# A change to a kernel

A Trainium2 kernel in raw Bass. Each change is traced through the code before it is run; then its result is given, and at the end why.

## The inputs

From the reference program:

~~~python
kernel_name = 'mk_vit_tower_cls_d2_tok_img1024_r4_108501'
~~~

The reference program's inputs, by name, type and shape:

~~~text
x: float32 [8, 1, 512, 256]
cls_tok: float32 [1, 1, 256]
L0_tok_w_qkv: float32 [768, 256]
L0_tok_b_qkv: float32 [768]
L0_tok_w_out: float32 [256, 256]
L0_tok_b_out: float32 [256]
L0_attn_W_alpha_w: float32 [256, 256]
L0_attn_W_alpha_b: float32 [256]
L0_attn_W_B_w: float32 [256, 256]
L0_attn_W_B_b: float32 [256]
L0_attn_W_C_w: float32 [256, 256]
L0_attn_W_C_b: float32 [256]
L0_attn_D_param: float32 [256]
L0_attn_ln_w: float32 [256]
L0_attn_ln_b: float32 [256]
L0_ffn_w1: float32 [1024, 256]
L0_ffn_conv_w: float32 [1024, 1, 3]
L0_ffn_conv_b: float32 [1024]
L0_ffn_w2: float32 [256, 1024]
L1_attn_W_in: float32 [1024, 256]
L1_attn_conv_w: float32 [512, 1, 4]
L1_attn_conv_b: float32 [512]
L1_attn_A_log: float32 [512, 16]
L1_attn_W_dt: float32 [512, 64]
L1_attn_b_dt: float32 [512]
L1_attn_W_B: float32 [16, 256]
L1_attn_W_C: float32 [16, 256]
L1_attn_W_out: float32 [256, 512]
L1_ffn_w_gate: float32 [1024, 256]
L1_ffn_w_up: float32 [1024, 256]
L1_ffn_w_down: float32 [256, 1024]
~~~

## The kernel

This version passes the check below. Parts that the changes do not touch are left out, as marked.

~~~python
from contextlib import ExitStack
import numpy as np
import concourse.bass as bass
from concourse import mybir
F32 = mybir.dt.float32
BF16 = mybir.dt.bfloat16
ALU = mybir.AluOpType
ACT = mybir.ActivationFunctionType
AX_X = mybir.AxisListType.X
RADD = bass.bass_isa.ReduceOp.add
B, S, D = 8, 512, 256
T = S + 1
P = 128
KT = D // P
H, HD = 16, 16
# ... lines 16 to 20 left out
DI, NS, DTR = 512, 16, 64
DT = DI // P
PAIR = 2
# ... lines 24 to 29 left out
BANK = 512
# ... lines 31 to 52 left out
def plan_fills():
    order = []
    def each(*names):
        for p in range(PAIR):
            order.extend((n, p) for n in names)
# ... lines 58 to 64 left out
        order.extend((n, p) for n in ("q0", "q1", "k0", "k1", "v0", "v1"))
    ln(0)
    each("a0", "a1", "u0", "u1")
    each("c0", "c1")
    ln(2)
    quantiser(0)
    each(*[f"f{c}" for c in range(HT)])
# ... lines 72 to 81 stand in the diff
    each(*GU_ORDER)
    quantiser(3)
    each("y0", "y1")
# ... lines 85 to 91 stand in the diff
LAG_ST, LAG_PV = 6, 10
M_TILE = 1
STEPS = HEADS + LAG_PV
O_STEP = LAG_PV + H + 3
TAIL_DVE = 2
# ... lines 97 to 109 left out
UNITS = {k: i for i, k in enumerate(plan_units())}
def build(nc, x, w, scratch, out):
    with ExitStack() as ctx:
        def sb(name, shape, dt=F32):
            return ctx.enter_context(nc.sbuf_tensor(name, shape, dt))
        signals = []
        def signal(name):
            signals.append(ctx.enter_context(nc.semaphore(name)))
            return signals[-1]
# ... lines 119 to 124 left out
        wx = sb("wx", [P, KT, DI]); wz = sb("wz", [P, KT, DI])
        wdt = sb("wdt", [DTR, DI])
# ... lines 127 to 130 left out
        sel = sb("sel", [96, 32], BF16)
        ones96 = sb("ones96", [96, P], BF16)
        bc0 = sb("bc0", [96, PAIR, 32], BF16)
        first = sb("first", [P, PAIR, 32])
        b0 = sb("b0", [P, PAIR, NS, DT])
        bxc0 = sb("bxc0", [P, PAIR, NS]); s0 = sb("s0", [P, PAIR])
        ident = sb("ident", [P, P])
        mean_w = sb("mean_w", [P, P])
        eps = sb("eps", [P, 1]); eps_sq = sb("eps_sq", [P, 1])
# ... lines 140 to 142 left out
        hres = sb("hres", [P, PAIR, KT, T])
# ... lines 144 to 147 left out
        bcp = sb("bcp", [96, PAIR, T + 1], BF16)
        big = sb("big", [P, 2 * (2 * HT * T + 16)])
# ... lines 150 to 164 left out
        def big_un(p):
            o = p * 2 * W8
            return big[:, o:o + KT * T].rearrange("p (c t) -> p c t", c=KT)
        def big_sq(p):
            o = p * 2 * W8 + KT * T
            return big[:, o:o + KT * T].rearrange("p (c t) -> p c t", c=KT)
        def big4(p, n):
            o = p * 2 * W8 + 2 * KT * T + n * DT * T
            return big[:, o:o + DT * T].rearrange("p (c t) -> p c t", c=DT)
        def mid2(p, n):
            o = p * 4 * DT * T + n * KT * T
            return mid[:, o:o + KT * T].rearrange("p (c t) -> p c t", c=KT)
        def mid1(p, n):
            o = p * 4 * DT * T + n * T
            return mid[:, o:o + T]
        def mid4(p, n):
            o = p * 4 * DT * T + n * DT * T
            return mid[:, o:o + DT * T].rearrange("p (c t) -> p c t", c=DT)
# ... lines 183 to 197 left out
        psum = ctx.enter_context(nc.psum_tensor("psum", [P, 8 * BANK], F32))
        def slot(name, p, rows=P):
            s, _ = FILLS[name, p]
            o = s * 2 * BANK + BANK - SPLIT
            return psum[0:rows, o:o + T]
# ... lines 203 to 217 left out
        c_psum = psum[:, 6 * BANK:7 * BANK]
# ... lines 219 to 223 left out
        pe_done, act_done, dve_done, pool_done = (
            ctx.enter_context(nc.semaphore(f"{n}_done")) for n in ("pe", "act", "dve", "pool"))
# ... lines 226 to 233 left out
        full = [signal(f"slot{k}_full") for k in range(4)]
# ... lines 235 to 241 left out
        unit_free = signal("unit_free")
# ... lines 243 to 252 left out
        cls_ready = signal("cls_ready")
        ln_centered = signal("ln_centered")
        ln_squared = signal("ln_squared")
        ln_rstd = signal("ln_rstd")
        ln_normed = signal("ln_normed")
# ... lines 258 to 262 left out
        h1_ready = signal("h1_ready")
# ... lines 264 to 279 left out
        h_ready = signal("h_ready")
        m_tap0 = signal("m_tap0")
# ... lines 282 to 287 stand in the diff
        sp_round = signal("sp_round")
        sp_sum = signal("sp_sum")
        dt_ready = signal("dt_ready")
        dtx_ready = signal("dtx_ready")
        b_spread = signal("b_spread")
        c_spread = signal("c_spread")
        bc_first = signal("bc_first")
        first_full = signal("first_full")
        first_copied = signal("first_copied")
        first_state = signal("first_state")
        decay = signal("decay")
        c_copied = signal("c_copied")
        b_used = signal("b_used")
        b_copied = signal("b_copied")
        b_pool = signal("b_pool")
        tail_pool = signal("tail_pool")
        tail_dve = signal("tail_dve")
        y_tail = signal("y_tail")
        scanned = signal("scanned")
        hc_ready = signal("hc_ready")
        y_summed = signal("y_summed")
        gated = signal("gated")
        h3_ready = signal("h3_ready")
# ... lines 311 to 317 left out
        plain = [(wq, "wq"), (wk, "wk"), (wv, "wv"), (wo, "wo"), (wa, "wa"), (wB, "wB"), (wC, "wC"), (wx, "wx"),
                 (wz, "wz"), (wbc, "wbc"), (wout, "wout")]
        n_plain = len(plain) + 3
        def col(name, k=0):
            return vec[:, VEC[name] + k:VEC[name] + k + 1]
        def q_of(q, p):
# ... lines 324 to 329 stand in the diff
            return PAIR * sum(Q_STEPS[:q]) + p * Q_STEPS[q] + n
        def q_inverse(q, p):
            return q_step(q, p, 4 if q == 3 else 2)
        readers = {}
        for p in range(PAIR):
            for c, name in enumerate(("q0", "q1", "k0", "k1")):
# ... lines 336 to 342 stand in the diff
                readers[f"S{q}", p] = (rows_copied, 2 * q_of(q, p))
            for c in range(2):
                readers[f"v{c}", p] = (v_ready, 2 * p + c + 1)
                readers[f"a{c}", p] = (alpha_ready, 2 * p + c + 1)
                readers[f"u{c}", p] = (u_ready, 2 * p + c + 1)
                readers[f"c{c}", p] = (h1_part, 2 * p + c + 1)
                readers[f"g{c}", p] = (res_scaled, 2 * p + c + 1)
                readers[f"y{c}", p] = (res_scaled, 2 * PAIR + 2 * p + c + 1)
                readers[f"w{c}", p] = (h3_ready, 2 * p + c + 1)
            for c in range(HT):
                readers[f"f{c}", p] = (f_copied if c in POOL_F else f_dve, tile_count(POOL_F, p, c))
                readers[f"G{c}", p] = (g_copied if c in POOL_G else g_dve, tile_count(POOL_G, p, c))
# ... lines 355 to 364 stand in the diff
        block = ctx.enter_context(nc.Block())
        @block.sync
        def _(sp):
# ... lines 368 to 434 left out
        def _(pe):
# ... lines 436 to 438 left out
            with pe.Fori(0, TURNS) as i:
                pe.wait_ge(turn_start, i + 1)
                pe.nop(nofuse=True)
                def slot_free(name, p):
                    s, n = FILLS[name, p]
                    if n:
                        sig, k = readers[in_slot[s, n - 1]]
                        pe.wait_ge(sig, k)
                def fill(name, p, products, rows=P):
                    slot_free(name, p)
                    o = slot(name, p, rows)
                    for a, b in ((0, SPLIT), (SPLIT, T)):
                        for n, (lhs, rhs) in enumerate(products):
# ... lines 452 to 473 stand in the diff
                        slot_free(f"T{q}", p)
                        for c, (t0, n) in enumerate(CHUNKS):
                            mm = nc.tensor.transpose(chunk(f"T{q}", p, c)[0:n, :], mid1(p, 6)[:, t0:t0 + n], ident[:, :])
                        mm.then_inc(full[FILLS[f"T{q}", p][0]], 1)
                def token_rows(q):
                    for p in range(PAIR):
                        for name, which, step in (("I", 2, q_inverse(q, p)), ("S", 3, q_step(q, p, Q_STEPS[q]))):
                            pe.wait_ge(q_scale, step)
# ... lines 482 to 516 left out
                    nc.tensor.matmul(unit(("S", h, t)), q_stack[0:ROWS_MAX, h % H, t * P:(t + 1) * P],
                                                  k_stack[0:ROWS_MAX, h % H, :], start=True, stop=True).then_inc(
                                                      unit_full, 1)
# ... lines 520 to 529 left out
                def values(g, t):
                    if t == 0:
                        pe.wait_ge(probs_ready, 2 * HG * (g + 1))
                        if g:
                            pe.wait_ge(o_copied, g)
                    for j in range(HG):
                        mm = nc.tensor.matmul(pv_bank[32 * j:32 * j + 32, :], vaug[:, g // NG, t, HG * (g % NG) + j],
                                              probs[:, g % 2, j, t], start=(t == 0), stop=(t == QT - 1))
                    if t == QT - 1:
                        mm.then_inc(pv_done, 1)
                def project(p, c):
                    pe.wait_ge(o_normed, NG * (p + 1))
                    unit_ready(("O", p, c))
                    for g in range(NG):
                        mm = nc.tensor.matmul(unit(("O", p, c)), wo[:, g, c * P:(c + 1) * P], onorm[:, g],
                                              start=(g == 0), stop=(g == NG - 1))
                    mm.then_inc(unit_full, 1)
# ... lines 547 to 580 left out
                for p in range(PAIR):
                    pe.wait_ge(q_ready, q_of(0, p))
                    for c in range(HT):
                        fill(f"f{c}", p, [(w1[:, k, c * P:(c + 1) * P], mid_bf(p, 1, 2)[:, k]) for k in range(KT)])
                token_maxima(1)
                token_rows(1)
                for p in range(PAIR):
                    pe.wait_ge(q_ready, q_of(1, p))
# ... lines 589 to 611 stand in the diff
                def spread_b(k):
                    if k:
                        pe.wait_ge(b_copied, k)
                    spread_row(k, k % NS, b_psum).then_inc(b_spread, 1)
# ... lines 616 to 648 stand in the diff
                    else:
# ... lines 650 to 663 stand in the diff
                    pe.wait_ge(q_ready, q_of(2, p))
                    for name in GU_ORDER:
                        wt, c = (wg if name[0] == "G" else wu), int(name[1])
                        fill(name, p, [(wt[:, k, c * P:(c + 1) * P], mid_bf(p, 1, 2)[:, k]) for k in range(KT)])
# ... lines 668 to 677 left out
        def _(act):
            def run(o, a, func, **kw):
                return nc.scalar.activation(o, a, func, **kw)
            def load_ln_exp():
                nc.scalar.preload_act_table_set("natural_log_exp_and_others")
            act.wait_ge(weights_in, 16 * n_plain)
            act.wait_ge(setup_dve, 1)
            run(aneg[:, :], vec[:, VEC["alog"]:VEC["alog"] + DT * NS], ACT.Exp).then_inc(setup_act, 1)
            act.wait_ge(setup_dve, SETUP_DVE)
            with act.Fori(0, TURNS) as i:
                act.wait_ge(turn_start, i + 1)
                act.nop(nofuse=True)
                def copy_rows(q):
                    for p in range(PAIR):
# ... lines 692 to 714 stand in the diff
                    for c, name in enumerate(("q0", "q1", "k0", "k1")):
                        wait_full(act, name, p)
                        run(parts[p][:, 0, c], flat_slot(name, p), ACT.Identity,
                            bias=col("bq" if c < 2 else "bk", c % 2)).then_inc(qk_high, 1)
# ... lines 719 to 725 left out
                for s in range(LAG_ST, STEPS + 2):
                    h = s - LAG_ST
                    r, k = divmod(s - LAG_PV - HG + 1, HG)
                    for u in range(2):
                        v = 2 * h + u
                        if h < HEADS:
# ... lines 732 to 736 left out
                            run(probs[:, h // HG % 2, h % HG, 2 * u:2 * u + 2], st_unit(v), ACT.Exp,
                                               scale=HD ** -0.5).then_inc(probs_ready, 1)
# ... lines 739 to 770 left out
                for s in range(PAIR * HT + 5):
# ... lines 772 to 776 left out
                    if 0 <= p < PAIR:
                        act.wait_ge(f_pool if c in POOL_F else f_dve, tile_count(POOL_F, p, c))
                        run(big8(p, 1)[:, c], big8(p, 0)[:, c], ACT.Identity, bias=col("cb", c),
                                     scale=col("cw", 3 * c + 1)).then_inc(f_mid, 1)
                    p, c = divmod(s - 5, HT)
                    if 0 <= p < PAIR:
                        act.wait_ge(f_tap2, HT * p + c + 1)
                        run(big8(p, 1)[:, c], big8(p, 1)[:, c], ACT.Silu).then_inc(f_silu, 1)
# ... lines 785 to 827 stand in the diff
                    act.wait_ge(b_used, k + 1)
# ... lines 829 to 834 stand in the diff
                            j = DT * k + c
                            if j >= 2:
                                act.wait_ge(scanned, j - 1)
                            run(a_psum(j), mid4(p, 2)[:, c, 1:T], ACT.Exp,
                                         scale=aneg[:, c * NS + n:c * NS + n + 1]).then_inc(decay, 1)
                            if c == 1:
                                if k >= 2:
                                    act.wait_ge(hc_ready, k - 1)
                                act.wait_ge(c_spread, k + 1)
# ... lines 844 to 850 stand in the diff
                    p, c = divmod(s, HT)
                    if s < PAIR * HT and c in POOL_G:
                        wait_full(act, f"G{c}", p)
                        run(big8(p, 0)[:, c], slot(f"G{c}", p), ACT.Copy).then_inc(g_copied, 1)
# ... lines 855 to 863 left out
        def _(dve):
            V = nc.vector
            def affine2(o, a, s1, s2, op0, op1=ALU.bypass):
                return V.tensor_scalar(o, a, s1, s2, op0, op1)
            def over_channels(row, tiles=KT):
                return row.unsqueeze(1).broadcast_to([P, tiles, T])
# ... lines 870 to 899 left out
            for (t, _), raw in zip(raw_w, raws):
                affine2(t[:, :, :].rearrange("p k c -> p (k c)"), raw, -1.0, None, ALU.max).then_inc(setup_dve, 1)
            done += len(raws)
            dve.wait_ge(setup_act, 1)
            affine2(aneg[:, :], aneg[:, :], -1.0, None, ALU.mult).then_inc(setup_dve, 1)
            assert done + 1 == SETUP_DVE
            dve.wait_ge(weights_in, 16 * n_plain)
            dve.wait_ge(setup_dve, SETUP_DVE)
# ... lines 908 to 913 stand in the diff
                        wait_full(dve, f"mean{q}", p)
# ... lines 915 to 926 stand in the diff
                                    apply_absolute_value=True).then_inc(absmax_part, 1)
                def scales(q, p):
                    wait_full(dve, f"T{q}", p)
                    m, step, inv, scale, up = (tok[:, p, k] for k in range(5))
                    n_full = len(CHUNKS) - 1
                    V.tensor_reduce(m[:, 0:n_full], chunk(f"T{q}", p, slice(0, n_full)), AX_X, ALU.max).then_inc(
                        token_max, 1)
                    V.tensor_reduce(m[0:1, n_full:], chunk(f"T{q}", p, n_full)[0:1, :], AX_X, ALU.max).then_inc(
                        token_max, 1)
                    dve.wait_ge(token_max, 2 * q_of(q, p))
                    n = 0
                    def next_step(ins):
                        nonlocal n
                        ins.then_inc(q_scale, 1)
                        n += 1
                        dve.wait_ge(q_scale, q_step(q, p, n))
                    if q == 3:
                        next_step(V.tensor_tensor(m, m, up, ALU.mult))
                    next_step(affine2(step, m, 1e-5, 1.0 / QMAX, ALU.max, ALU.mult))
                    next_step(V.reciprocal(inv, step))
                    if q == 3:
                        next_step(V.tensor_tensor(inv, inv, up, ALU.mult))
                    assert q_step(q, p, n) == q_inverse(q, p)
                    if q == 2:
                        next_step(affine2(up, step, wscale[:, 3:4], None, ALU.mult))
                    k = (0, 1, 2, 4)[q]
                    next_step(affine2(scale, step, wscale[:, k:k + 1], None, ALU.mult))
                    assert n == Q_STEPS[q]
# ... lines 955 to 1003 left out
                    V.tensor_reduce(negmax[:, h // HG % 2, k:k + 1], unit(("S", h, t)), AX_X, ALU.max,
                                    negate=True).then_inc(unit_free, 1)
# ... lines 1006 to 1060 left out
                for s in range(PAIR * HT + 4):
# ... lines 1062 to 1067 left out
                    if 0 <= p < PAIR:
                        hd, acc = big8(p, 0)[:, c], big8(p, 1)[:, c]
# ... lines 1070 to 1073 left out
                    if 0 <= p < PAIR:
                        hd, acc = big8(p, 0)[:, c], big8(p, 1)[:, c]
# ... lines 1076 to 1083 left out
                absmax(1, 1, big8(1, 1))
                for p in range(PAIR):
                    scales(1, p)
                for p in range(PAIR):
# ... lines 1088 to 1094 stand in the diff
                    V.tensor_copy(dst, ps).then_inc(bc_split, 1)
                    dve.wait_ge(bc_split, 6 * p + 1)
                    V.tensor_tensor(r1, ps, dst, ALU.subtract).then_inc(bc_split, 1)
                    dve.wait_ge(bc_split, 6 * p + 2)
                    V.tensor_copy(dst[32:64], r1[32:64]).then_inc(bc_split, 1)
                    V.tensor_copy(dst[64:96], r1[64:96]).then_inc(bc_split, 1)
                    dve.wait_ge(bc_split, 6 * p + 4)
# ... lines 1102 to 1131 stand in the diff
                        dve.wait_ge(hc_ready, k - 2)
                    m = b_dve(k)
# ... lines 1134 to 1139 stand in the diff
                    k = PAIR * NS - 1
                    dve.wait_ge(c_copied, k + 1)
                    dve.wait_ge(y_summed, k - 1)
# ... lines 1143 to 1171 stand in the diff
                        gate(p - 1)
                    dve.wait_ge(b_used, k + 1)
                    for c in range(DT):
                        dve.wait_ge(decay, DT * k + c + 1)
                        if c == b_dve(k):
# ... lines 1177 to 1193 stand in the diff
                    p, c = divmod(s, HT)
                    if s < PAIR * HT and c not in POOL_G:
                        dve.wait_ge(rows_copied, 2 * q_of(2, p))
                        wait_full(dve, f"G{c}", p)
                        V.tensor_tensor(big8(p, 0)[:, c], slot(f"G{c}", p), mid1(p, 9), ALU.mult).then_inc(g_dve, 1)
# ... lines 1199 to 1217 left out
        def _(pool):
            G = nc.gpsimd
# ... lines 1220 to 1231 left out
            with pool.Fori(0, TURNS) as i:
# ... lines 1233 to 1250 left out
                for p in range(PAIR):
                    pool.wait_ge(rows_copied, 2 * q_of(0, p))
                    for c in POOL_F:
                        pool.wait_ge(f_copied, tile_count(POOL_F, p, c))
                        G.tensor_tensor(big8(p, 0)[:, c], big8(p, 0)[:, c], mid1(p, 9), ALU.mult).then_inc(f_pool, 1)
                for p in range(PAIR):
                    pool.wait_ge(rows_copied, 2 * q_of(1, p) - 1)
                    G.tensor_tensor(
                        big8(p, 0)[:, DVE_TILES:], big8(p, 1)[:, DVE_TILES:],
                        mid1(p, 8).unsqueeze(1).broadcast_to([P, HT - DVE_TILES, T]), ALU.mult).then_inc(pool_scaled, 1)
                for p in range(PAIR):
# ... lines 1262 to 1271 stand in the diff
                def spread_pool(k):
                    m = b_dve(k)
                    if k >= 3:
                        pool.wait_ge(hc_ready, k - 2)
# ... lines 1276 to 1284 stand in the diff
                    if k >= 2:
                        pool.wait_ge(y_summed, k - 1)
                    G.tensor_tensor(st(1, k), st(0, k), c_row(k).unsqueeze(1).broadcast_to([P, DT, S]), ALU.mult).then_inc(
# ... lines 1288 to 1359 left out
~~~

## The check

Each version is built for the chip and then run in the instruction-level simulator with its race detector on. The run must end, and the outputs must be finite and agree with the reference within bounds. A version can fail by a data race, a semaphore race, a deadlock, NaN or inf, wrong values, a read of memory that it has not written, or a refusal by the build. The simulator fills memory that was never written with NaN and refuses most reads of bytes that still belong to an earlier tile.

## Change 1, to the kernel above

~~~diff
--- before.py
+++ after.py
@@ -72,10 +72,21 @@
     quantiser(1)
     each("g0", "g1")
     ln(3)
-    each(*[f"d{c}" for c in range(DT)])
-    each("bc")
-    each(*[f"x{c}" for c in range(DT)])
-    each(*[f"z{c}" for c in range(DT)])
+    def tiles(name, p):
+        order.extend((f"{name}{c}", p) for c in range(DT))
+    tiles("d", 0)
+    tiles("x", 0)
+    order.extend((("bc", 0), ("bc", 1)))
+    tiles("d", 1)
+    tiles("x", 1)
+    order.append(("first", 0))
+    tiles("z", 0)
+    for c in range(DT):
+        while len(order) % 4 != c % 2:
+            order.append(None)
+        order.append((f"z{c}", 1))
+    while len(order) % 4 != 2:
+        order.append(None)
     each("w0", "w1")
     ln(4)
     quantiser(2)
@@ -85,7 +96,8 @@
     return order
 FILLS = {}
 for _i, _f in enumerate(plan_fills()):
-    FILLS[_f] = (_i % 4, _i // 4)
+    if _f:
+        FILLS[_f] = (_i % 4, sum(1 for _s, _ in FILLS.values() if _s == _i % 4))
 NFILL = [sum(1 for s, _ in FILLS.values() if s == k) for k in range(4)]
 NGRP = PAIR * NG
 HEADS = PAIR * H
@@ -282,6 +294,7 @@
         m_tap = signal("m_tap")
         m_silu = signal("m_silu")
         z_silu = signal("z_silu")
+        z_raw = signal("z_raw")
         bc_split = signal("bc_split")
         sp_pre = signal("sp_pre")
         sp_act = signal("sp_act")
@@ -324,6 +337,8 @@
             return q * PAIR + p + 1
         def ln_of(q, p):
             return q_of(max(q - 1, 0), p)
+        def rstd_step(n, p, step):
+            return 2 * PAIR * n + (2 * p + step if n == 4 else PAIR * step + p) + 1
         numbers = [sig.num for sig in signals]
         signal_range = range(min(numbers), max(numbers) + 1)
         def q_step(q, p, n):
@@ -336,7 +351,7 @@
                 readers[name, p] = (qk_rest, 3 * (4 * p + c) + 1)
             for q in (0, 2, 3, 4):
                 readers[f"mean{q}", p] = (ln_centered, ln_of(q, p))
-                readers[f"var{q}", p] = (ln_rstd, 2 * PAIR * max(q, 1) + p + 1)
+                readers[f"var{q}", p] = (ln_rstd, rstd_step(max(q, 1), p, 0))
             for q in range(4):
                 readers[f"T{q}", p] = (token_max, 2 * q_of(q, p))
                 readers[f"I{q}", p] = (rows_copied, 2 * q_of(q, p) - 1)
@@ -355,10 +370,15 @@
                 readers[f"U{c}", p] = (prod, HT * p + c + 1)
             for c in range(DT):
                 readers[f"x{c}", p] = (m_tap, 3 * (DT * p + c) + 3)
-                readers[f"z{c}", p] = (z_silu, DT * p + c + 1)
+                readers[f"z{c}", p] = (z_raw, c + 1) if p else (z_silu, c + 1)
                 readers[f"d{c}", p] = (sp_pre, DT * p + c + 1)
             readers["bc", p] = (bc_split, 6 * p + 2)
+        readers["first", 0] = (first_copied, 1)
         in_slot = {place: key for key, place in FILLS.items()}
+        def wait_before_scan(eng, s):
+            keys = [key for key in list(FILLS)[:list(FILLS).index(("w0", 0))] if FILLS[key][0] == s]
+            sig, k = readers[keys[-1]]
+            eng.wait_ge(sig, k)
         def wait_full(eng, name, p):
             s, n = FILLS[name, p]
             eng.wait_ge(full[s], n + 1)
@@ -452,22 +472,26 @@
                             mm = nc.tensor.matmul(o[:, a:b], lhs, rhs[:, a:b], start=(n == 0),
                                                   stop=(n == len(products) - 1))
                     mm.then_inc(full[FILLS[name, p][0]], 1)
+                def mean(q, p, stream):
+                    if q == 2:
+                        pe.wait_ge(h1_ready, 2 * p + 2)
+                    elif q == 3:
+                        pe.wait_ge(h_ready, 2 * p + 2)
+                    elif q == 4:
+                        pe.wait_ge(h3_ready, 2 * p + 2)
+                    else:
+                        pe.wait_ge(cls_ready, p + 1)
+                        pe.wait_ge(unit_free, UNITS["O", p, 1] + 1)
+                    fill(f"mean{q}", p, [(mean_w[:, :], stream[:, k]) for k in range(KT)])
+                def variance(q, p):
+                    pe.wait_ge(ln_squared, ln_of(q, p))
+                    sq = big_sq(p) if q == 3 else mid2(p, 2)
+                    fill(f"var{q}", p, [(mean_w[:, :], sq[:, k]) for k in range(KT)])
                 def layer_norm(q, stream):
                     for p in range(PAIR):
-                        if q == 2:
-                            pe.wait_ge(h1_ready, 2 * p + 2)
-                        elif q == 3:
-                            pe.wait_ge(h_ready, 2 * p + 2)
-                        elif q == 4:
-                            pe.wait_ge(h3_ready, 2 * p + 2)
-                        else:
-                            pe.wait_ge(cls_ready, p + 1)
-                            pe.wait_ge(unit_free, UNITS["O", p, 1] + 1)
-                        fill(f"mean{q}", p, [(mean_w[:, :], stream(p)[:, k]) for k in range(KT)])
+                        mean(q, p, stream(p))
                     for p in range(PAIR):
-                        pe.wait_ge(ln_squared, ln_of(q, p))
-                        sq = big_sq(p) if q == 3 else mid2(p, 2)
-                        fill(f"var{q}", p, [(mean_w[:, :], sq[:, k]) for k in range(KT)])
+                        variance(q, p)
                 def token_maxima(q):
                     for p in range(PAIR):
                         pe.wait_ge(absmax_part, q_of(q, p))
@@ -589,23 +613,31 @@
                     for c in range(KT):
                         fill(f"g{c}", p, [(w2[:, k, c * P:(c + 1) * P], mid_bf(p, 5, HT)[:, k]) for k in range(HT)])
                 layer_norm(3, lambda p: hres[:, p])
-                for p in range(PAIR):
-                    pe.wait_ge(ln_normed, q_of(3, p))
+                def project_in(name, p, wt):
                     for c in range(DT):
-                        fill(f"d{c}", p, [(wdt[:, c * P:(c + 1) * P], big_un(p)[0:DTR, 0])])
+                        if wt is wdt:
+                            fill(f"{name}{c}", p, [(wdt[:, c * P:(c + 1) * P], big_un(p)[0:DTR, 0])])
+                        else:
+                            fill(f"{name}{c}", p, [(wt[:, k, c * P:(c + 1) * P], big_un(p)[:, k]) for k in range(KT)])
+                pe.wait_ge(ln_normed, q_of(3, 0))
+                project_in("d", 0, wdt)
+                project_in("x", 0, wx)
+                pe.wait_ge(ln_normed, q_of(3, 1))
                 for p in range(PAIR):
                     fill("bc", p, [(wbc[:, k], big_un(p)[:, k]) for k in range(KT)], rows=96)
-                for p in range(PAIR):
-                    for c in range(DT):
-                        fill(f"x{c}", p, [(wx[:, k, c * P:(c + 1) * P], big_un(p)[:, k]) for k in range(KT)])
-                for p in range(PAIR):
-                    for c in range(DT):
-                        fill(f"z{c}", p, [(wz[:, k, c * P:(c + 1) * P], big_un(p)[:, k]) for k in range(KT)])
-                pe.wait_ge(z_silu, DT * PAIR)
+                project_in("d", 1, wdt)
+                project_in("x", 1, wx)
+                slot_free("first", 0)
+                pe.wait_ge(bc_first, 1)
+                nc.tensor.matmul(slot("first", 0)[:, 0:PAIR * 32], ones96[:, :],
+                                 bc0[:, :, :].rearrange("p b r -> p (b r)"), start=True, stop=True).then_inc(
+                                     full[FILLS["first", 0][0]], 1)
+                project_in("z", 0, wz)
                 pe.wait_ge(bc_split, 6 * PAIR)
-                pe.wait_ge(bc_first, 1)
-                nc.tensor.matmul(c_psum[:, 0:PAIR * 32], ones96[:, :], bc0[:, :, :].rearrange("p b r -> p (b r)"),
-                                 start=True, stop=True).then_inc(first_full, 1)
+                for k in (2, 3):
+                    wait_before_scan(pe, k)
+                def late_z(c):
+                    fill(f"z{c}", 1, [(wz[:, k, c * P:(c + 1) * P], big_un(1)[:, k]) for k in range(KT)])
                 def spread_row(k, r, o):
                     return nc.tensor.matmul(o, sel[:, r:r + 1].broadcast_to([96, P]), bcp[:, k // NS, 1:T],
                                             start=True, stop=True)
@@ -616,33 +648,43 @@
                 def spread_c(k):
                     if k:
                         pe.wait_ge(c_copied, k)
-                    else:
-                        pe.wait_ge(first_copied, 1)
                     spread_row(k, NS + k % NS, c_psum).then_inc(c_spread, 1)
                 def add_y(k):
                     n = k % NS
                     pe.wait_ge(hc_ready, k + 1)
                     if n == 0 and k:
-                        pe.wait_ge(gated, k // NS)
+                        pe.wait_ge(gated, 2 * (k // NS))
                     for c in range(DT):
                         mm = nc.tensor.matmul(y_psum[:, c], ident[:, :], st(1, k)[:, c], start=(n == 0),
                                               stop=(n == NS - 1))
                     mm.then_inc(y_summed, 1)
                 spread_b(0)
                 spread_c(0)
+                late_z(0)
+                late_z(1)
                 spread_b(1)
                 for k in range(PAIR * NS):
                     if k + 2 < PAIR * NS:
                         spread_b(k + 2)
                     if k + 1 < PAIR * NS:
                         spread_c(k + 1)
-                    if k:
+                    if k == 0:
+                        late_z(2)
+                        late_z(3)
+                        pe.wait_ge(z_raw, DT)
+                    if 0 < k < PAIR * NS - 1:
                         add_y(k - 1)
-                pe.wait_ge(gated, PAIR - 1)
-                pe.wait_ge(scanned, DT * NS * PAIR)
                 def project(p, c):
                     fill(f"w{c}", p, [(wout[:, k, c * P:(c + 1) * P], mid4(p, 0)[:, k]) for k in range(DT)])
+                add_y(PAIR * NS - 3)
+                pe.wait_ge(gated, 2 * (PAIR - 1))
+                pe.wait_ge(scanned, DT * NS * PAIR)
                 project(0, 0)
+                pe.wait_ge(c_copied, NS * PAIR)
+                pe.wait_ge(b_copied, NS * PAIR)
+                pe.wait_ge(tail_dve, DT - TAIL_DVE)
+                project(0, 1)
+                add_y(PAIR * NS - 2)
                 for n, c in enumerate(TAIL_ORDER):
                     if c < TAIL_DVE:
                         pe.wait_ge(tail_pool, c + 1)
@@ -650,14 +692,13 @@
                         pe.wait_ge(tail_dve, c - TAIL_DVE + 1)
                     nc.tensor.matmul(y_psum[:, c], ident[:, :], st(1, PAIR * NS - 1)[:, c], start=False,
                                      stop=True).then_inc(y_tail, 1)
-                pe.wait_ge(c_copied, NS * PAIR)
-                pe.wait_ge(b_copied, NS * PAIR)
-                pe.wait_ge(tail_dve, DT - TAIL_DVE)
-                project(0, 1)
-                pe.wait_ge(gated, PAIR - 1 + DT)
+                mean(4, 0, hres[:, 0])
+                pe.wait_ge(gated, 2 * (PAIR - 1) + 1 + DT)
                 project(1, 0)
                 project(1, 1)
-                layer_norm(4, lambda p: hres[:, p])
+                variance(4, 0)
+                mean(4, 1, hres[:, 1])
+                variance(4, 1)
                 token_maxima(2)
                 token_rows(2)
                 for p in range(PAIR):
@@ -692,23 +733,25 @@
                         for n, name in enumerate(("I", "S")):
                             wait_full(act, f"{name}{q}", p)
                             run(mid1(p, 8 + n), slot(f"{name}{q}", p), ACT.Copy).then_inc(rows_copied, 1)
+                def square(q, p):
+                    act.wait_ge(ln_centered, ln_of(q, p))
+                    xc = big_un(p) if q == 3 else mid2(p, 0)
+                    sq = big_sq(p) if q == 3 else mid2(p, 2)
+                    run(sq, xc, ACT.Square).then_inc(ln_squared, 1)
                 def layer_norm(q):
                     for p in range(PAIR):
-                        act.wait_ge(ln_centered, ln_of(q, p))
-                        xc = big_un(p) if q == 3 else mid2(p, 0)
-                        sq = big_sq(p) if q == 3 else mid2(p, 2)
-                        run(sq, xc, ACT.Square).then_inc(ln_squared, 1)
+                        square(q, p)
                     if q == 0:
                         rstd(0, "var0", 14, scale=1.0 + EPS, bias=eps_sq[:, 0:1])
                         rstd(1, "var0", 15, bias=eps[:, 0:1])
                     else:
                         rstd(q, f"var{q}", 14, bias=eps[:, 0:1])
-                def rstd(n, name, row, **kw):
-                    for p in range(PAIR):
+                def rstd(n, name, row, pairs=range(PAIR), **kw):
+                    for p in pairs:
                         wait_full(act, name, p)
                         run(mid1(p, row), slot(name, p), ACT.Ln, **kw).then_inc(ln_rstd, 1)
-                    for p in range(PAIR):
-                        act.wait_ge(ln_rstd, 2 * PAIR * n + p + 1)
+                    for p in pairs:
+                        act.wait_ge(ln_rstd, rstd_step(n, p, 0))
                         run(mid1(p, row), mid1(p, row), ACT.Exp, scale=-0.5).then_inc(ln_rstd, 1)
                 load_ln_exp()
                 for p in range(PAIR):
@@ -785,43 +828,50 @@
                 load_ln_exp()
                 copy_rows(1)
                 layer_norm(3)
-                for p in range(PAIR):
+                def dt_in(p):
                     for c in range(DT):
                         wait_full(act, f"d{c}", p)
                         run(mid4(p, 2)[:, c], slot(f"d{c}", p), ACT.Identity, bias=col("bdt", c)).then_inc(sp_pre, 1)
                     act.wait_ge(sp_pre, DT * (p + 1))
                     run(mid4(p, 3), mid4(p, 2), ACT.Abs).then_inc(sp_act, 1)
+                    act.wait_ge(sp_act, 3 * p + 1)
+                    run(mid4(p, 3), mid4(p, 3), ACT.Exp, scale=-1.0).then_inc(sp_act, 1)
+                def log_term(p):
+                    act.wait_ge(sp_act, 3 * p + 2)
+                    run(big4(p, 0), mid4(p, 3), ACT.Ln, bias=1.0).then_inc(sp_act, 1)
                 def first_tap(p, c):
                     wait_full(act, f"x{c}", p)
                     run(mid4(p, 0)[:, c], slot(f"x{c}", p), ACT.Identity, bias=col("mb", c),
                                   scale=col("mw", 4 * c + 3)).then_inc(m_tap0, 1)
-                for p in range(PAIR):
-                    act.wait_ge(sp_act, p + 1)
-                    run(mid4(p, 3), mid4(p, 3), ACT.Exp, scale=-1.0).then_inc(sp_act, 1)
-                for p in range(PAIR):
-                    first_tap(0, 2 * p)
-                    first_tap(0, 2 * p + 1)
-                    act.wait_ge(sp_act, PAIR + p + 1)
-                    run(big4(p, 0), mid4(p, 3), ACT.Ln, bias=1.0).then_inc(sp_act, 1)
+                dt_in(0)
+                first_tap(0, 0)
+                first_tap(0, 1)
+                log_term(0)
+                first_tap(0, 2)
+                first_tap(0, 3)
+                dt_in(1)
+                log_term(1)
+                for c in range(DT):
+                    first_tap(1, c)
                 nc.scalar.preload_act_table(ACT.Silu)
                 for c in range(DT):
-                    first_tap(1, c)
                     act.wait_ge(m_tap, 3 * c + 3)
                     run(mid4(0, 0)[:, c], mid4(0, 0)[:, c], ACT.Silu).then_inc(m_silu, 1)
+                wait_full(act, "first", 0)
+                run(first[:, :, :].rearrange("p b r -> p (b r)"), slot("first", 0)[:, 0:PAIR * 32], ACT.Copy).then_inc(
+                    first_copied, 1)
                 for c in range(DT):
+                    act.wait_ge(m_tap, 3 * (DT + c) + 3)
+                    run(mid4(1, 0)[:, c], mid4(1, 0)[:, c], ACT.Silu).then_inc(m_silu, 1)
                     wait_full(act, f"z{c}", 0)
                     run(mid4(0, 1)[:, c], slot(f"z{c}", 0), ACT.Silu).then_inc(z_silu, 1)
-                    act.wait_ge(m_tap, 3 * (DT + c) + 3)
-                    run(mid4(1, 0)[:, c], mid4(1, 0)[:, c], ACT.Silu).then_inc(m_silu, 1)
-                for c in range(DT):
+                load_ln_exp()
+                act.wait_ge(dt_ready, 1)
+                for k in (2, 3):
+                    wait_before_scan(act, k)
+                def take_z(c):
                     wait_full(act, f"z{c}", 1)
-                    run(mid4(1, 1)[:, c], slot(f"z{c}", 1), ACT.Silu).then_inc(z_silu, 1)
-                load_ln_exp()
-                act.wait_ge(first_full, 1)
-                run(first[:, :, :].rearrange("p b r -> p (b r)"), c_psum[:, 0:PAIR * 32], ACT.Copy).then_inc(
-                    first_copied, 1)
-                act.wait_ge(dt_ready, PAIR)
-                act.wait_ge(bc_split, 6 * PAIR)
+                    run(mid4(1, 1)[:, c], slot(f"z{c}", 1), ACT.Copy).then_inc(z_raw, 1)
                 def copy_b(k):
                     if k >= 2:
                         act.wait_ge(b_pool, k - 1)
@@ -829,6 +879,7 @@
                     run(b_row(k), b_psum, ACT.Copy).then_inc(b_copied, 1)
                 copy_b(0)
                 for p in range(PAIR):
+                    act.wait_ge(dt_ready, p + 1)
                     for n in range(NS):
                         k = NS * p + n
                         for c in range(DT):
@@ -844,7 +895,17 @@
                                 run(c_row(k), c_psum, ACT.Copy).then_inc(c_copied, 1)
                                 if k + 1 < PAIR * NS:
                                     copy_b(k + 1)
-                layer_norm(4)
+                                if k == 0:
+                                    for z in range(DT):
+                                        take_z(z)
+                nc.scalar.preload_act_table(ACT.Silu)
+                act.wait_ge(z_raw, DT)
+                for c in range(DT):
+                    run(mid4(1, 1)[:, c], mid4(1, 1)[:, c], ACT.Silu).then_inc(z_silu, 1)
+                load_ln_exp()
+                for p in range(PAIR):
+                    square(4, p)
+                    rstd(4, "var4", 14, (p,), bias=eps[:, 0:1])
                 nc.scalar.preload_act_table(ACT.Silu)
                 copy_rows(2)
                 for s in range(PAIR * HT + 2):
@@ -908,6 +969,13 @@
             with dve.Fori(0, TURNS) as i:
                 dve.wait_ge(turn_start, i + 1)
                 dve.nop(nofuse=True)
+                def centre(q, p):
+                    wait_full(dve, f"mean{q}", p)
+                    V.tensor_tensor(mid2(p, 0), hres[:, p], over_channels(slot(f"mean{q}", p)),
+                                    ALU.subtract).then_inc(ln_centered, 1)
+                def normalise(q, p):
+                    dve.wait_ge(ln_rstd, rstd_step(q, p, 1))
+                    V.tensor_tensor(mid2(p, 0), mid2(p, 0), over_channels(mid1(p, 14)), ALU.mult).then_inc(ln_normed, 1)
                 def layer_norm(q, stream):
                     xc = [big_un(p) if q == 3 else mid2(p, 0) for p in range(PAIR)]
                     for p in range(PAIR):
@@ -915,12 +983,12 @@
                         V.tensor_tensor(xc[p], stream(p), over_channels(slot(f"mean{q}", p)),
                                         ALU.subtract).then_inc(ln_centered, 1)
                     for p in range(PAIR):
-                        dve.wait_ge(ln_rstd, 2 * PAIR * q + PAIR + p + 1)
+                        dve.wait_ge(ln_rstd, rstd_step(q, p, 1))
                         o = mid2(p, 1) if q == 0 else xc[p]
                         V.tensor_tensor(o, xc[p], over_channels(mid1(p, 14)), ALU.mult).then_inc(ln_normed, 1)
                     if q == 0:
                         for p in range(PAIR):
-                            dve.wait_ge(ln_rstd, 3 * PAIR + p + 1)
+                            dve.wait_ge(ln_rstd, rstd_step(1, p, 1))
                             V.tensor_tensor(xc[p], xc[p], over_channels(mid1(p, 15)), ALU.mult).then_inc(ln_normed, 1)
                 def absmax(q, p, a):
                     V.tensor_reduce(mid1(p, 6), a.rearrange("p c t -> p t c"), AX_X, ALU.max,
@@ -1088,7 +1156,20 @@
                     quantise(1, p, big8(p, 1), big8(p, 0), mid_bf(p, 5, HT), HT)
                 add_ffn(0, "g")
                 layer_norm(3, lambda p: hres[:, p])
-                for p in range(PAIR):
+                def round_term(p):
+                    dve.wait_ge(sp_act, 3 * p + 2)
+                    affine2(big4(p, 1), mid4(p, 3), 1.0, 1.0, ALU.add, ALU.subtract).then_inc(sp_round, 1)
+                def taps(p, c):
+                    k = DT * p + c
+                    dve.wait_ge(m_tap0, k + 1)
+                    xp, acc = slot(f"x{c}", p), mid4(p, 0)[:, c]
+                    for n in range(1, 4):
+                        if n > 1:
+                            dve.wait_ge(m_tap, 3 * k + n - 1)
+                        V.scalar_tensor_tensor(out=acc[:, n:T], in0=xp[:, 0:T - n], scalar=col("mw", 4 * c + 3 - n),
+                                                        in1=acc[:, n:T], op0=ALU.mult, op1=ALU.add).then_inc(
+                                                            m_tap, 1)
+                def split_bc(p):
                     ps, dst = slot("bc", p, 96), bcp[:, p, 0:T]
                     r1, r2 = big_sq(p)[0:96, 0], big_sq(p)[0:96, 1]
                     wait_full(dve, "bc", p)
@@ -1102,30 +1183,27 @@
                     V.tensor_tensor(r2[64:96], r1[64:96], dst[64:96], ALU.subtract).then_inc(bc_split, 1)
                     dve.wait_ge(bc_split, 6 * p + 5)
                     V.tensor_copy(dst[64:96], r2[64:96]).then_inc(bc_split, 1)
-                dve.wait_ge(bc_split, 6 * PAIR)
-                V.tensor_tensor(bc0[:, :, :], sel[:, :].unsqueeze(1).broadcast_to([96, PAIR, 32]),
-                                bcp[:, :, 0:1].broadcast_to([96, PAIR, 32]), ALU.mult).then_inc(bc_first, 1)
-                for p in range(PAIR):
-                    dve.wait_ge(sp_act, PAIR + p + 1)
-                    affine2(big4(p, 1), mid4(p, 3), 1.0, 1.0, ALU.add, ALU.subtract).then_inc(sp_round, 1)
-                for p in range(PAIR):
-                    for c in range(DT):
-                        k = DT * p + c
-                        dve.wait_ge(m_tap0, k + 1)
-                        xp, acc = slot(f"x{c}", p), mid4(p, 0)[:, c]
-                        for n in range(1, 4):
-                            if n > 1:
-                                dve.wait_ge(m_tap, 3 * k + n - 1)
-                            V.scalar_tensor_tensor(out=acc[:, n:T], in0=xp[:, 0:T - n], scalar=col("mw", 4 * c + 3 - n),
-                                                            in1=acc[:, n:T], op0=ALU.mult, op1=ALU.add).then_inc(
-                                                                m_tap, 1)
-                for p in range(PAIR):
+                def step_size(p):
                     flat = mid4(p, 2).rearrange("p c t -> p (c t)")
                     dve.wait_ge(sp_sum, 2 * p + 2)
                     V.scalar_tensor_tensor(out=flat, in0=flat, scalar=0.0,
                                                        in1=big4(p, 1).rearrange("p c t -> p (c t)"),
                                                        op0=ALU.max, op1=ALU.add).then_inc(dt_ready, 1)
-                dve.wait_ge(dt_ready, PAIR)
+                taps(0, 0)
+                round_term(0)
+                for c in range(1, DT):
+                    taps(0, c)
+                split_bc(0)
+                split_bc(1)
+                dve.wait_ge(bc_split, 6 * PAIR)
+                V.tensor_tensor(bc0[:, :, :], sel[:, :].unsqueeze(1).broadcast_to([96, PAIR, 32]),
+                                bcp[:, :, 0:1].broadcast_to([96, PAIR, 32]), ALU.mult).then_inc(bc_first, 1)
+                round_term(1)
+                taps(1, 0)
+                step_size(0)
+                for c in range(1, DT):
+                    taps(1, c)
+                step_size(1)
                 def spread(k):
                     dve.wait_ge(b_spread, k + 1)
                     if k >= 3:
@@ -1134,6 +1212,7 @@
                     V.tensor_tensor(st(0, k)[:, 0:m], mid4(k // NS, 3)[:, 0:m, 1:T],
                                     b_psum.unsqueeze(1).broadcast_to([P, m, S]), ALU.mult).then_inc(b_used, 1)
                 def gate(p):
+                    first_output(p)
                     dve.wait_ge(y_summed, NS * (p + 1))
                     V.tensor_tensor(mid4(p, 0)[:, :, 1:T], y_psum, mid4(p, 1)[:, :, 1:T], ALU.mult).then_inc(gated, 1)
                 def finish_scan():
@@ -1143,29 +1222,38 @@
                     for c in range(TAIL_DVE, DT):
                         dve.wait_ge(scanned, DT * k + c + 1)
                         V.tensor_tensor(st(1, k)[:, c], st(0, k)[:, c], c_psum, ALU.mult).then_inc(tail_dve, 1)
+                    for c in range(KT):
+                        take_projected(0, c)
+                    first_output(PAIR - 1)
                     for n, c in enumerate(TAIL_ORDER):
                         dve.wait_ge(y_tail, n + 1)
                         V.tensor_tensor(mid4(PAIR - 1, 0)[:, c, 1:T], y_psum[:, c], mid4(PAIR - 1, 1)[:, c, 1:T],
                                         ALU.mult).then_inc(gated, 1)
+                def first_states(p):
+                    x0 = mid4(p, 3)[:, :, 0]
+                    dve.wait_ge(dtx_ready, p + 1)
+                    V.tensor_tensor(b0[:, p], x0.unsqueeze(1).broadcast_to([P, NS, DT]),
+                                    first[:, p, 0:NS].unsqueeze(2).broadcast_to([P, NS, DT]), ALU.mult).then_inc(
+                                        first_state, 1)
+                def first_output(p):
+                    x0 = mid4(p, 3)[:, :, 0]
+                    dve.wait_ge(z_silu, DT * (p + 1))
+                    V.scalar_tensor_tensor(out=mid4(p, 0)[:, :, 0], in0=x0, scalar=s0[:, p:p + 1],
+                                           in1=mid4(p, 1)[:, :, 0], op0=ALU.mult, op1=ALU.mult).then_inc(gated, 1)
                 dve.wait_ge(first_copied, 1)
                 for p in range(PAIR):
                     V.tensor_tensor(bxc0[:, p], first[:, p, 0:NS], first[:, p, NS:2 * NS], ALU.mult).then_inc(
                         first_state, 1)
                 dve.wait_ge(first_state, PAIR)
                 V.tensor_reduce(s0[:, :], bxc0[:, :, :], AX_X, ALU.add).then_inc(first_state, 1)
-                dve.wait_ge(dtx_ready, PAIR)
-                dve.wait_ge(first_state, PAIR + 1)
-                for p in range(PAIR):
-                    x0 = mid4(p, 3)[:, :, 0]
-                    V.tensor_tensor(b0[:, p], x0.unsqueeze(1).broadcast_to([P, NS, DT]),
-                                    first[:, p, 0:NS].unsqueeze(2).broadcast_to([P, NS, DT]), ALU.mult).then_inc(
-                                        first_state, 1)
-                    V.scalar_tensor_tensor(out=mid4(p, 0)[:, :, 0], in0=x0, scalar=s0[:, p:p + 1],
-                                           in1=mid4(p, 1)[:, :, 0], op0=ALU.mult, op1=ALU.mult).then_inc(first_state, 1)
-                dve.wait_ge(first_state, 3 * PAIR + 1)
+                first_states(0)
+                dve.wait_ge(first_state, PAIR + 2)
                 spread(0)
                 for k in range(PAIR * NS):
                     p, n = divmod(k, NS)
+                    if k == NS - 2:
+                        first_states(1)
+                        dve.wait_ge(first_state, PAIR + 3)
                     if k + 1 < PAIR * NS:
                         spread(k + 1)
                     if n == 1 and p:
@@ -1177,17 +1265,22 @@
                             dve.wait_ge(b_pool, k + 1)
                         V.tensor_tensor_scan(st(0, k)[:, c], a_psum(DT * k + c), st(0, k)[:, c], b0[:, p, n, c:c + 1],
                                              ALU.mult, ALU.add).then_inc(scanned, 1)
+                def take_projected(p, c):
+                    wait_full(dve, f"w{c}", p)
+                    V.tensor_tensor(hres[:, p, c], hres[:, p, c], slot(f"w{c}", p), ALU.add).then_inc(h3_ready, 1)
                 finish_scan()
-                for p in range(PAIR):
-                    for c in range(KT):
-                        wait_full(dve, f"w{c}", p)
-                        V.tensor_tensor(hres[:, p, c], hres[:, p, c], slot(f"w{c}", p), ALU.add).then_inc(h3_ready, 1)
-                layer_norm(4, lambda p: hres[:, p])
-                for p in range(PAIR):
-                    dve.wait_ge(ln_normed, q_of(4, p))
-                    absmax(2, p, mid2(p, 0))
-                for p in range(PAIR):
-                    scales(2, p)
+                centre(4, 0)
+                for c in range(KT):
+                    take_projected(1, c)
+                normalise(4, 0)
+                dve.wait_ge(ln_normed, q_of(4, 0))
+                absmax(2, 0, mid2(0, 0))
+                centre(4, 1)
+                scales(2, 0)
+                normalise(4, 1)
+                dve.wait_ge(ln_normed, q_of(4, 1))
+                absmax(2, 1, mid2(1, 0))
+                scales(2, 1)
                 for p in range(PAIR):
                     quantise(2, p, mid2(p, 0), mid2(p, 2), mid_bf(p, 1, 2), KT)
                 for s in range(PAIR * HT + 3):
@@ -1262,10 +1355,10 @@
                     e, u1 = mid4(p, 3), big4(p, 1)
                     pool.wait_ge(sp_round, p + 1)
                     G.tensor_tensor(u1, e, u1, ALU.subtract).then_inc(sp_sum, 1)
-                    pool.wait_ge(sp_act, 2 * PAIR + p + 1)
+                    pool.wait_ge(sp_act, 3 * p + 3)
                     pool.wait_ge(sp_sum, 2 * p + 1)
                     G.tensor_tensor(u1, big4(p, 0), u1, ALU.add).then_inc(sp_sum, 1)
-                for p in range(PAIR):
+                def inject(p):
                     pool.wait_ge(dt_ready, p + 1)
                     pool.wait_ge(m_silu, DT * (p + 1))
                     G.tensor_tensor(mid4(p, 3), mid4(p, 2), mid4(p, 0), ALU.mult).then_inc(dtx_ready, 1)
@@ -1276,9 +1369,12 @@
                     pool.wait_ge(b_copied, k + 1)
                     G.tensor_tensor(st(0, k)[:, m:DT], mid4(k // NS, 3)[:, m:DT, 1:T],
                                     b_row(k).unsqueeze(1).broadcast_to([P, DT - m, S]), ALU.mult).then_inc(b_pool, 1)
-                pool.wait_ge(dtx_ready, PAIR)
+                inject(0)
+                pool.wait_ge(dtx_ready, 1)
                 spread_pool(0)
                 spread_pool(1)
+                inject(1)
+                pool.wait_ge(dtx_ready, 2)
                 for k in range(PAIR * NS - 1):
                     pool.wait_ge(scanned, DT * (k + 1))
                     pool.wait_ge(c_copied, k + 1)
~~~

### Trace

1. Hunks in order.
- plan_fills: new fill order d0, x0, bc, d1, x1, "first", z0, z1 with None padding; touches PSUM slots 0 to 3.
- FILLS: the count per slot skips None.
- New signal z_raw; rstd_step renumbers ln_rstd for n=4; readers gains "first", and its z1 entries change to z_raw; wait_before_scan is new.
- PE: layer_norm split into mean and variance; "first" matmul moves from c_psum to a slot; late_z runs inside the scan; gated thresholds change; add_y and the tail are reordered.
- ACT: sp_act renumbered; take_z; late Silu of z1; layer norm 4 per p.
- DVE: reordered prologue; first_output moves into gate and finish_scan; tail interleaved.
- Pool: sp_act threshold; inject(1) moves after spread_pool(1).

2. Slot indices. Fills before "d": q,k,v 12, ln(0) 4 (mean and var each), a,u 8, c 4, ln(2) 4, quantiser 6 (T, I, S), f 2·HT, quantiser 6, g 4, ln(3) 4: 52 + 2·HT. The line of HT is left out; HT even, and so offset 0, is taken. Then d0 slots 0-3, x0 0-3, bc 0,1, d1 2,3,0,1, x1 2,3,0,1, first slot 2, z0 3,0,1,2. Length mod 4 is 3; padding puts z1 in slots 0,1,0,1 and w(0,0), w(1,0), w(0,1), w(1,1) (channel, p) in 2,3,0,1. The padding fixes z1 and w for any offset. c_psum is bank 6, slot 3. y_psum is four banks written by add_y; its definition is left out, and with a_psum, b_psum and c_psum in use it fits banks 0-3.

3. Prologue deadlock? PE x(c,0) waits sp_pre, given by dt_in(0). bc0 waits m_tap 3, bc1 m_tap 6: first_tap(0,0), (0,1) on ACT, taps on DVE; round_term(0) needs sp_act 2, reached in dt_in(0). d(0,1), d(1,1) wait m_tap 9, 12; d(2,1), d(3,1) wait bc_split 2, 8, which DVE gives after taps(0,3). "first" waits m_tap 15 = taps(1,0), behind round_term(1), needing sp_act 5 from dt_in(1), which needs only d1 fills. z(0,0) waits m_tap 18; step_size(0) before it needs sp_sum 2 from Pool: sp_round 1, sp_act 3. z(3,0) waits first_copied, which ACT issues before the z0 Silus. The chain runs through.

4. sp_act: Abs 3p+1, Exp 3p+2, Ln 3p+3, in ACT order dt_in(0), log_term(0), dt_in(1), log_term(1), each self-waited. Pool 3p+3 and DVE 3p+2 match.

5. big_sq and big4: split_bc writes big_sq(p), after ln_normed via the bc fill; big4 lies beyond 2·KT·T. Disjoint.

6. Scan entry into slots 2, 3. Last keys: slot 2 z(3,0), reader z_silu 4; slot 3 z(0,0), z_silu 1. PE and ACT both wait these. The x1 reads by DVE in those slots precede by the slot_free chain (first after m_tap 15, z(0,0) after m_tap 18). Closed by `wait_before_scan`.

7. late_z. z(0,1) waits z_silu 2, z(1,1) z_silu 3; z(2,1), z(3,1) wait z_raw 1, 2. take_z runs at k=0, c=1, after copy_b(1). PE at k=0 issues spread_b(2), waiting b_copied 2 = copy_b(1), which needs b_spread 2 and b_used 2. DVE spread(1) comes before the k=0 scans and needs only b_spread 2; spread_b(1) follows late_z(1). spread_c(1) needs c_copied 1. No cycle. `pe.wait_ge(z_raw, DT)` precedes add_y(0), so y_psum does not overlap the z reads. take_z delays decay 3, 4 but waits only on PE.

8. add_y count. The loop condition `0 < k < PAIR * NS - 1` gives k=1..30, so add_y(0)..add_y(29). After the loop stands `add_y(PAIR * NS - 3)` = add_y(29). Is 29 issued twice? At k=30 the loop calls add_y(29); the condition 30 < 31 holds. So add_y(29) is issued twice, then add_y(30). The original issued add_y(0..30) once each. With n = 13, start is False both times; the Trainium skill, PSUM page, states that a matmul without first_mm accumulates where the bit is set. The term for state 13 of p=1 is added twice into y.

9. Consequence for y_summed. It reaches 30 after the first add_y(29), 31 after the second, 32 after add_y(30). finish_scan waits `y_summed >= k - 1` = 30, then DVE writes `st(1, k)[:, c]` with k=31 for c ≥ 2. Pool's `wait_ge(y_summed, k - 1)` before writing st(1,k) shows a ring of two: value k-1 means add_y(k-2) finished. So st(1,31) shares its buffer with st(1,29). The second add_y(29) reads st(1,29) for all c. Its only waits are hc_ready 30, and it follows spread_c(31) at k=30. DVE's write waits c_copied 32, y_summed 30 and scanned 127, 128. None follows the second add_y(29): c_copied 32 comes from ACT after c_spread 32, issued before it; y_summed 30 is met by the first. `scanned` is DVE's own count, depending on decay, b_pool and b_used, which depend on spread_b(31) at k=29. The PE read and the DVE write are unordered. The st definition is left out, but the ring size follows from the printed waits.

10. The wait y_summed ≥ 30 itself is met by one definite increment, since matmuls complete in order on PE. gate(0) waits 16, unaffected. If the turn reset clears it, the extra count has no later effect. Not a semaphore race.

11. gated: first_output(0) 1, gate(0) 2, first_output(1) 3, tail 4..7. PE waits 2 at add_y(16), 2 before project(0,0), 7 before project(1,·). Consistent. first_output reads s0 after first_state 4 was waited; mid4(p,0) column 0 was read by inject(p), covered by dtx_ready in first_states(p).

12. first_states(1) at k=14 waits dtx_ready 2; inject(1) follows spread_pool(1), needing b_copied 2, dt_ready 2, m_silu 8, all early. ACT waits dt_ready 2 before p=1. Runs through.

13. Tail. project(0,1) waits tail_dve 2; DVE take_projected(0,c) then first_output(1) needs z_silu 8, given after ACT's loop. mean(4,0) falls in slot 2, waits h3_ready 2. w(0,1) in slot 0 waits gated 7. var(4,0) is slot 0, waits h3_ready 3, which follows centre(4,0). PE order is var(4,0) before mean(4,1), while the plan lists mean p1 (slot 3) first; they are different slots, so counts hold. centre(4,0) writes mid2(0,0) over mid4(0,0), after project(0,·) was read. rstd_step(4,p,·) gives 17,18,19,20, matching ACT order. scales(2,0) on DVE comes before centre's successor normalise(4,1); T2 p0 fill on PE follows variance(4,1), which needs square(4,1) after centre(4,1), issued before scales(2,0). No cycle.

14. Weighing. The repeated add_y(29) gives wrong values for p=1 on every schedule, but only at the final comparison. During the run the repeated read of st(1,29) has no ordering against the DVE and Pool tail writes of st(1,31) into the same buffer, and the missing order exists on every schedule. The detector should report that data race first.

Verdict before the run: it fails with a data race (chance of passing: 3 in 100).

### Result

The version failed with a data race.

~~~text
RaceCondition: Single-core race (core 0)
WRITE(big) without proper synchronization with prior op READ(big) which is PE instruction #998, but this WRITE is only synchronized with PE instructions through #997.
Prior Instruction I-1828 :  PE Matmult wait:S[hc_ready]>=30 out=[dt.float32@psum_set:[[4096, 128], [1, 512]]] in=[dt.float32@big_set+8192:[[16448, 128], [1, 512]], dt.float32@ident_set:[[128, 128], [1, 128]]] start_tensor_calc=False stop_tensor_calc=False tile_size=(128, 128) tile_position=(0, 0) 
Current Instruction I-5014 :  PL TensorTensor wait:S[scanned]>=125 out=[dt.float32@big_set+8192:[[16448, 128], [1, 512]]] in=[dt.float32@big_set+2048:[[16448, 128], [1, 512]], dt.float32@big_set+10752:[[16448, 128], [1, 512]]] op=AluOpType.mult  update:S[tail_pool]++1
~~~

## Trying a fix

Steps 8 and 9 found it: PE #998, waiting hc_ready 30, is a matmul of the repeated `add_y(PAIR * NS - 3)`, reading big at 8192. Pool's tail_pool write to 8192 is synchronized only through #997. The loop already supplies add_y(29), so the extra call must go.

~~~diff
--- before.py
+++ after.py
@@ -677,5 +677,4 @@
                 def project(p, c):
                     fill(f"w{c}", p, [(wout[:, k, c * P:(c + 1) * P], mid4(p, 0)[:, k]) for k in range(DT)])
-                add_y(PAIR * NS - 3)
                 pe.wait_ge(gated, 2 * (PAIR - 1))
                 pe.wait_ge(scanned, DT * NS * PAIR)
~~~

The loop issues add_y(0) to add_y(29) and the tail issues add_y(30), each once. Count 30 of y_summed now covers the last read of state 29 before Pool and DVE reuse its buffer, and the state is added once. No wait needs a count above 31 in the printed lines; the turn total returns to 31. The interleaved layer norm after the scan has not been run yet and could hide a second fault, though its printed counts agree. Chance of passing: 90 in 100.

The patched version passed the check.

The pass confirms that dropping the repeat clears the race, and the outputs agree within bounds; the patched version was not run on a chip. The patch cures the fault and keeps the rest of the change: add_y(29) still stands in the loop at k = 30, and add_y(30) still follows `project(0, 1)`. The claim before the run that count 30 also holds back Pool rests on a left-out wait; the message supports it, since it shows the Pool write synchronized through PE #997, the last matmul of the first add_y(29). No hunk of the change was tested alone. The loop bound is another place to mend: with `k < PAIR * NS - 2` and the tail call kept, PE would issue the same instructions in the same order. That form was not run.

## Why change 1 failed

The rule comes from the code: y_summed at `k - 1` frees a buffer of `st(1, k)` only if each add_y is issued once. The printed `wait_ge(y_summed, k - 1)` lines of the Pool loop and of `finish_scan` rely on that; the Pool tail's own wait is left out. Before the change, `if k:` issued each index once. A chip would be harmed: the Trainium skill, PSUM page, states that a matmul without `first_mm` accumulates where the bit is set, so an extra term enters y.

The trace in hindsight. Steps 8 and 9 decided it and hold. Step 9 followed the DVE write in `finish_scan`; the message names the Pool tail write, which step 14 added although those lines are left out. Step 2 rested on a guessed even HT and the left-out `y_psum`, step 9 on an inferred ring of two, which the shared address `big_set+8192` supports. The double sum comes from the same line and never showed as a message, since the race came first. The pass of the patched version settles the deadlock and slot doubts of steps 3, 7 and 13 for the simulator.

To carry over. When a loop bound changes and iterations are peeled out after the loop, list the indices that loop and tail issue together and confirm each occurs once. A repeated accumulating matmul adds its term twice and, if it is issued after the increment that meets the freeing count, reads its ring buffer after the count that frees it.
